# A change to a kernel

A Trainium2 kernel in raw Bass. Each change is traced through the code before it is run; then its result is given, and at the end why.

## The inputs

From the reference program:

~~~python
kernel_name = 'mk_rec_standalone_d1_rec_r8_88d6e7'
~~~

The reference program's inputs, by name, type and shape:

~~~text
r_visual: float32 [2048, 256]
r_user_id: int32 [2048]
r_hour: int32 [2048]
r_scale: float32 [2048, 1]
r_gender: int32 [2048]
r_age: int32 [2048]
r_attribute: int32 [2048]
L0_rec_user_emb: float32 [125000, 64]
L0_rec_hour_emb: float32 [24, 64]
L0_rec_gender_emb: float32 [2, 64]
L0_rec_age_emb: float32 [8, 64]
L0_rec_attr_emb: float32 [40, 64]
L0_rec_visu_w: float32 [64, 256]
L0_rec_visu_b: float32 [64]
L0_rec_fm_w: float32 [2, 125074]
L0_rec_fm_b: float32 [2]
L0_rec_w1: float32 [512, 384]
L0_rec_b1: float32 [512]
L0_rec_w2: float32 [512, 512]
L0_rec_b2: float32 [512]
L0_rec_w3: float32 [2, 512]
L0_rec_b3: float32 [2]
~~~

## The kernel

This version passes the check below. Parts that the changes do not touch are left out, as marked.

~~~python
import concourse.bass as bass
from concourse import mybir
from contextlib import ExitStack
P = 128
ROWS = 2048
GROUP = 256
TILES_PER_GROUP = GROUP // P
GROUPS = ROWS // GROUP
TILES = ROWS // P
EMB = 64
VIS = 256
HIDDEN = 512
HALF = HIDDEN // 2
KT = HIDDEN // P
FIELD_SIZES = (24, 2, 8, 40)
LOOKUP = sum(FIELD_SIZES)
BIAS_ROWS = 2
ROWS_A = LOOKUP + BIAS_ROWS
ROWS_B = LOOKUP - FIELD_SIZES[0]
USERS = 125000
VOCAB = USERS + LOOKUP
TAB_COLS = 2 * EMB + 4
SMALL = 4
REST_COLS = EMB + SMALL
FM_COLS = TAB_COLS + REST_COLS
TAIL = TILES - 2 * TILES_PER_GROUP
ALONE = TILES - 2
FOLD_COLS = 2 * P
EARLY_COLS = FOLD_COLS + 3
VISW_COLS = 2 * EMB + 1
ADDED_TILES = 2
def rec_program(nc, visual, user_ids, lookup_inputs, scale_cols, user_emb, fm_user, hidden1_w, fold_w,
                early_in_dram, visu_w, identity, bias1, lookup_tables, w2, out_rows, out):
    fp32 = mybir.dt.float32
    fp32r = mybir.dt.float32r
    bf16 = mybir.dt.bfloat16
    i32 = mybir.dt.int32
    ALU = mybir.AluOpType
    ACT = mybir.ActivationFunctionType
    AX = mybir.AxisListType.X
    ctx = ExitStack()
    with ctx:
        def sb(name, shape, dt=fp32):
            return ctx.enter_context(nc.sbuf_tensor(name, shape, dt))
        def pb(name, shape, dt=fp32):
            return ctx.enter_context(nc.psum_tensor(name, shape, dt))
        def sem(name):
            return ctx.enter_context(nc.semaphore(name))
        def r(ap):
            return ap.bitcast(fp32r)
        ids = sb("ids", [P, TILES], i32)
        lookup_in = sb("lookup_in", [P, GROUPS, 2, GROUP], i32)
        scale_c = sb("scale_c", [P, TILES])
        vis_in = sb("vis_in", [P, GROUPS, 2, GROUP])
        early = sb("early", [P, EARLY_COLS])
        fold_t = early[:, 0:FOLD_COLS].rearrange("p (n r) -> p n r", n=2)
        code_of = early[:, FOLD_COLS:FOLD_COLS + 1]
        sign_of = early[:, FOLD_COLS + 1:FOLD_COLS + 2]
        rest_of = early[:, FOLD_COLS + 2:FOLD_COLS + 3]
        visw_in = sb("visw_in", [P, VISW_COLS])
        visw = visw_in[:, 0:2 * EMB].rearrange("p (k d) -> p k d", k=2)
# ... lines 62 to 85 left out
        emb_idx = sb("emb_idx", [P, TILES], i32)
        fm_idx = sb("fm_idx", [P, TILES], i32)
        user_rows = sb("user_rows", [P, TILES, EMB])
        fm_rows = sb("fm_rows", [P, TILES, 2])
        scale_signed = sb("scale_signed", [P, 2, GROUP])
        scale_part = sb("scale_part", [P, 2, GROUP])
        hot_scaled = sb("hot_scaled", [P, 2, GROUP])
        hot = sb("hot", [P, 2, GROUP])
        vis_hi = sb("vis_hi", [P, 2, 2, GROUP])
        vis_lo = sb("vis_lo", [P, 2, 2, GROUP])
        vis_rest = sb("vis_rest", [P, GROUP])
        xa_hi = sb("xa_hi", [P, 2, GROUP])
        xa_lo = sb("xa_lo", [P, 2, GROUP])
        h_hi = sb("h_hi", [P, 2, KT, GROUP])
        h_lo = sb("h_lo", [P, 2, KT, GROUP])
        face_scaled = sb("face_scaled", [P, 2, TILES_PER_GROUP, EMB])
        fm_sum = sb("fm_sum", [P, TILES, EMB])
        fm_small = sb("fm_small", [P, TILES, SMALL + REST_COLS])
        small = sb("small", [P, TILES, SMALL])
        fm_rest = sb("fm_rest", [P, TILES, EMB])
        fm_total = sb("fm_total", [P, TILES, EMB])
        fm_sq = sb("fm_sq", [P, TILES, EMB])
        norm_out = sb("norm_out", [P, TILES, EMB])
        total_out = sb("total_out", [P, TILES - TAIL, EMB])
        sum_sq = sb("sum_sq", [P, TILES])
        user_norm = sb("user_norm", [P, TILES])
        scale2 = sb("scale2", [P, TILES])
        norms = sb("norms", [P, 4, TILES])
        base_lin = sb("base_lin", [P, TILES, 2])
        base = sb("base", [P, TILES, 2])
        hidden2 = sb("hidden2", [P, ADDED_TILES, HIDDEN])
        dot_sink = sb("dot_sink", [P, 4, HIDDEN])
        w3_diff = sb("w3_diff", [P, HIDDEN])
        mlp = sb("mlp", [P, TILES, 2])
        half_dots = sb("half_dots", [P, 2])
        last_base = sb("last_base", [P, 2])
        logits = sb("logits", [P, ALONE, 2])
        top = sb("top", [P, ALONE])
        shifted = sb("shifted", [P, ALONE, 2])
        expd = sb("expd", [P, TILES, 2])
        denom = sb("denom", [P, TILES])
        inv = sb("inv", [P, TILES])
        negated = sb("negated", [P, 2, 2])
        lowest = sb("lowest", [P, 2])
        probs = sb("probs", [P, TILES, 2])
# ... lines 131 to 172 left out
        plain_ready = sem("plain_ready")
# ... lines 174 to 176 left out
        vis_lo_done = sem("vis_lo_done")
        vis_ready = sem("vis_ready")
        vis_rest_done = sem("vis_rest_done")
        vis_summed = sem("vis_summed")
        xa_ready = sem("xa_ready")
        xa_hi_done = sem("xa_hi_done")
        xa_lo_done = sem("xa_lo_done")
        h_ready = sem("h_ready")
        first_ready = sem("first_ready")
        first_hi_done = sem("first_hi_done")
        first_lo_done = sem("first_lo_done")
        h_hi_done = sem("h_hi_done")
        h_lo_done = sem("h_lo_done")
        fm_ready = sem("fm_ready")
        fm_face_done = sem("fm_face_done")
        fm_taken = sem("fm_taken")
        l2_ready = sem("l2_ready")
        l2_seeded = sem("l2_seeded")
        user_norm_done = sem("user_norm_done")
        users_added = sem("users_added")
        totals_ready = sem("totals_ready")
        squares_ready = sem("squares_ready")
        sum_sq_done = sem("sum_sq_done")
        half_done = sem("half_done")
        base_done = sem("base_done")
        logits_shifted = sem("logits_shifted")
        exp_done = sem("exp_done")
        early_logits = sem("early_logits")
        early_top = sem("early_top")
        early_sums = sem("early_sums")
        early_inv = sem("early_inv")
        alone_low = sem("alone_low")
        alone_exp = sem("alone_exp")
        probs_done = sem("probs_done")
        def tiles(g):
            return slice(g * TILES_PER_GROUP, (g + 1) * TILES_PER_GROUP)
        def codes(g):
            return lookup_in[:, g, 0, :]
        def scales(g):
            return lookup_in[:, g, 1, :].bitcast(fp32)
        def fold_bank(half):
            return (ps_fm, ps_l2[2])[half][:, 0:HALF]
        def xa_bank(g):
            return ps_fm if g == 1 else ps_xa
        def inputs_of(g):
            return xa_bank(g)[:, GROUP:2 * GROUP]
        def first_bank(m):
            return ps_h[m][:, 0, :] if m < 2 else ps_l2[3][:, (m - 2) * GROUP:(m - 1) * GROUP]
        def first_part(n):
            return (ps_h[n][:, 0, :], slice(n, n + 1)) if n < 2 else (ps_l2[3][:], slice(2, 4))
        def last_half(half):
            return ps_l2[(3, 0)[half]][:, half * HALF:(half + 1) * HALF]
        block = ctx.enter_context(nc.Block())
        @block.sync
        def _(sp):
            def group_in(g):
                sp.dma_start(vis_in[:, g], visual[:, g]).then_inc(visual_in[g], 16)
                sp.dma_start(lookup_in[:, g], lookup_inputs[:, g]).then_inc(lookups_in[g], 16)
            def w2_chunk(k):
                sp.dma_start(w2_raw[:, k, :], w2[:, k, :]).then_inc(w2_in[k], 16)
# ... lines 237 to 245 left out
            w2_chunk(1)
            w2_chunk(2)
            w2_chunk(3)
            sp.dma_start(lookup_in[:, 1], lookup_inputs[:, 1]).then_inc(lookups_in[1], 16)
            sp.dma_start(tab[:], lookup_tables).then_inc(tab_in, 16)
            sp.dma_start(scale_c[:], scale_cols).then_inc(scale_c_in, 16)
            sp.dma_start(out_b[:], out_rows.rearrange("(a j) n -> a j n", a=1)
                         .to_broadcast([P, 3, HIDDEN])).then_inc(out_rows_in, 16)
            for g in range(2, GROUPS):
                group_in(g)
            sp.wait_ge(probs_done, 3)
            sp.dma_start(out, probs[:]).then_inc(out_done, 16)
            sp.wait_ge(out_done, 16)
        @block.gpsimd
        def _(pool):
            def gather_users(lo, hi):
                for t in range(lo, hi):
                    nc.gpsimd.indirect_dma_start(
                        out=user_rows[:, t, :], out_offset=None, in_=user_emb,
                        in_offset=bass.IndirectOffsetOnAxis(ap=emb_idx[:, t:t + 1], axis=0),
                    ).then_inc(user_in[t // TILES_PER_GROUP], 16)
            def add_rest(ts, count):
                nc.gpsimd.tensor_tensor(out=fm_rest[:, ts, :], in0=fm_small[:, ts, SMALL:SMALL + EMB],
                                        in1=user_rows[:, ts, :], op=ALU.add).then_inc(users_added, 1)
                pool.wait_ge(users_added, count)
            nc.gpsimd.memset(fold_bias[:], 0.0).then_inc(bias_zeroed, 1)
            pool.wait_ge(emb_idx_ready, 1)
            gather_users(0, 4)
            pool.wait_ge(w2_in[KT - 1], 16)
            gather_users(4, TILES)
            pool.wait_ge(fm_idx_ready, 1)
            for t in range(TILES):
                nc.gpsimd.indirect_dma_start(
                    out=fm_rows[:, t, :], out_offset=None, in_=fm_user,
                    in_offset=bass.IndirectOffsetOnAxis(ap=fm_idx[:, t:t + 1], axis=0),
                ).then_inc(fm_rows_in, 16)
            for g in range(GROUPS):
                pool.wait_ge(user_in[g], 16 * TILES_PER_GROUP)
            pool.wait_ge(fm_taken, GROUPS - 2)
            add_rest(slice(0, TAIL), 1)
            nc.gpsimd.tensor_tensor(out=fm_total[:, 0:TAIL, :], in0=fm_sum[:, 0:TAIL, :],
                                    in1=fm_rest[:, 0:TAIL, :], op=ALU.add).then_inc(totals_ready, 1)
            pool.wait_ge(totals_ready, 1)
            nc.gpsimd.tensor_tensor(out=fm_sq[:, 0:TAIL, :], in0=fm_total[:, 0:TAIL, :],
                                    in1=fm_total[:, 0:TAIL, :], op=ALU.mult).then_inc(squares_ready, 1)
            for g in range(GROUPS - 2, GROUPS):
                pool.wait_ge(fm_face_done, g + 1)
                add_rest(tiles(g), g - (GROUPS - 2) + 2)
                pool.wait_ge(fm_taken, g + 1)
                nc.gpsimd.tensor_tensor(out=fm_total[:, tiles(g), :], in0=fm_sum[:, tiles(g), :],
                                        in1=fm_rest[:, tiles(g), :], op=ALU.add).then_inc(totals_ready, 1)
            both = lambda x: x.rearrange("p (t a) -> p t a", a=1).to_broadcast([P, ALONE, 2])
            pool.wait_ge(dots_done, ALONE)
            pool.wait_ge(base_done, 1)
            nc.gpsimd.tensor_tensor(out=logits[:], in0=mlp[:, 0:ALONE, :], in1=base[:, 0:ALONE, :],
                                    op=ALU.add).then_inc(early_logits, 1)
            pool.wait_ge(early_top, 1)
            nc.gpsimd.tensor_tensor(out=shifted[:], in0=logits[:], in1=both(top[:]),
                                    op=ALU.subtract).then_inc(logits_shifted, 1)
            pool.wait_ge(exp_done, 1)
            nc.gpsimd.tensor_tensor(out=denom[:, 0:ALONE], in0=expd[:, 0:ALONE, 0], in1=expd[:, 0:ALONE, 1],
                                    op=ALU.add).then_inc(early_sums, 1)
            pool.wait_ge(early_inv, 1)
            nc.gpsimd.tensor_tensor(out=probs[:, 0:ALONE, :], in0=expd[:, 0:ALONE, :], in1=both(inv[:, 0:ALONE]),
                                    op=ALU.mult).then_inc(probs_done, 1)
        @block.scalar
        def _(act):
            def round_scale(g, parity):
                act.wait_ge(lookups_in[g], 16)
                if g >= 2:
                    act.wait_ge(scale_merged, g - 1)
                nc.scalar.activation(scale_signed[:, parity, :].bitcast(fp32r), scales(g), ACT.Copy,
                                     scale=sign_of).then_inc(scale_rounded, 1)
            def visual_hi(g, parity):
                act.wait_ge(visual_in[g], 16)
                nc.scalar.activation(r(vis_hi[:, parity, :, :]), vis_in[:, g], ACT.Copy).then_inc(vis_hi_done, 1)
            def projection_rest(g):
                act.wait_ge(vis_ready, g + 1)
                if g >= 1:
                    act.wait_ge(vis_summed, g)
                nc.scalar.activation(vis_rest[EMB:P, :], xa_bank(g)[0:EMB, 0:GROUP],
                                     ACT.Copy).then_inc(vis_rest_done, 1)
            def inputs_hi(g, parity):
                act.wait_ge(xa_ready, g + 1)
                act.wait_ge(vis_summed, g + 1)
                nc.scalar.activation(r(xa_hi[:, parity, :]), inputs_of(g), ACT.Identity,
                                     bias=visb).then_inc(xa_hi_done, 1)
            def fm_scale(g, parity):
                act.wait_ge(fm_ready, g + 1)
                ps = ps_fm[:, 0:TILES_PER_GROUP * FM_COLS].rearrange("p (t c) -> p t c", c=FM_COLS)
                nc.scalar.activation(fm_small[:, tiles(g), :], ps[:, :, 2 * EMB:FM_COLS], ACT.Copy)
                for t in range(TILES_PER_GROUP):
                    tile = g * TILES_PER_GROUP + t
                    last = nc.scalar.activation(face_scaled[:, parity, t, :], ps[:, t, 0:EMB], ACT.Copy,
                                                scale=scale_c[:, tile:tile + 1])
                last.then_inc(fm_face_done, 1)
            def user_norms(g):
                act.wait_ge(user_in[g], 16 * TILES_PER_GROUP)
                for t in range(g * TILES_PER_GROUP, (g + 1) * TILES_PER_GROUP):
                    last = nc.scalar.activation(norm_out[:, t, :], user_rows[:, t, :], ACT.Square,
                                                accum_out=user_norm[:, t:t + 1])
                last.then_inc(user_norm_done, 1)
            def total_norms(g):
                act.wait_ge(totals_ready, g - (GROUPS - 2) + 2)
                for t in range(g * TILES_PER_GROUP, (g + 1) * TILES_PER_GROUP):
                    last = nc.scalar.activation(total_out[:, t - TAIL, :], fm_total[:, t, :], ACT.Square,
                                                accum_out=sum_sq[:, t:t + 1])
                last.then_inc(sum_sq_done, 1)
            def hidden_hi(g, parity, j):
                act.wait_ge(h_ready, (g - 1) * 2 + j + 1)
                nc.scalar.activation(r(h_hi[:, parity, 2 * j:2 * j + 2, :]), ps_h[j][:],
                                     ACT.Relu).then_inc(h_hi_done, 1)
            def first_hi(n):
                bank, ks = first_part(n)
                act.wait_ge(first_ready, n + 1)
                nc.scalar.activation(r(h_hi[:, 0, ks, :]).rearrange("p k r -> p (k r)"), bank,
                                     ACT.Relu).then_inc(first_hi_done, 1)
            def seed(tile):
                if tile >= 4:
                    act.wait_ge(dots_done, tile - 3)
                elif tile == 2:
                    act.wait_ge(fold_lo_done, 2)
                else:
                    act.wait_ge(first_lo_done, 3)
                nc.scalar.activation(ps_l2[tile % 4][:], b2_b, ACT.Copy).then_inc(l2_seeded, 1)
            def fold_half_hi(half):
                act.wait_ge(fold_done, half + 1)
                hc = slice(half * HALF, (half + 1) * HALF)
                nc.scalar.activation(r(fold_hi[:, hc]), fold_bank(half), ACT.Copy).then_inc(fold_hi_done, 1)
            def w2_split(k):
                act.wait_ge(w2_in[k], 16)
                nc.scalar.activation(r(w2_hi[:, k, :]), w2_raw[:, k, :], ACT.Copy).then_inc(w2_hi_done[k], 1)
            act.wait_ge(bias_zeroed, 1)
            nc.scalar.dma_start(fold_bias[LOOKUP:LOOKUP + 1, :], bias1).then_inc(bias_in, 16)
            act.wait_ge(early_in, 16)
            nc.scalar.activation(fold_t[EMB:P, 0, :], fold_t[EMB:P, 0, :], ACT.Tanh)
            nc.scalar.activation(fold_t[:, 1, :], fold_t[:, 1, :], ACT.Tanh).then_inc(tables_tanh, 1)
            act.wait_ge(visw_in_done, 16)
            nc.scalar.activation(r(visw_hi), visw, ACT.Copy).then_inc(visw_hi_done, 1)
            fold_half_hi(0)
# ... lines 386 to 388 left out
            projection_rest(0)
            act.wait_ge(w1_in, 16)
            nc.scalar.activation(r(w1_hi[:]), w1_raw[:], ACT.Copy).then_inc(w1_hi_done, 1)
            visual_hi(1, 1)
# ... lines 393 to 402 left out
            inputs_hi(1, 1)
            act.wait_ge(tab_in, 16)
            nc.scalar.activation(tab[:, 0:EMB], tab[:, 0:EMB], ACT.Tanh).then_inc(act_step, 1)
            act.wait_ge(act_step, 1)
            nc.scalar.activation(norm_sink[:, 0, :], tab[0:ROWS_A, EMB:2 * EMB], ACT.Square,
                                 accum_out=tab[0:ROWS_A, 2 * EMB + 2:2 * EMB + 3])
            nc.scalar.activation(norm_sink[:, 1, :], tab[0:ROWS_A, 0:EMB], ACT.Square,
                                 accum_out=tab[0:ROWS_A, 2 * EMB + 3:2 * EMB + 4]).then_inc(act_step, 1)
            act.wait_ge(act_step, 2)
            nc.scalar.activation(r(tab_all[:, 0:TAB_COLS]), tab[:], ACT.Copy, scale=sign_of).then_inc(tab_signed, 1)
            visual_hi(2, 0)
            act.wait_ge(out_rows_in, 16)
            seed(2)
            hidden_hi(1, 1, 0)
            round_scale(2, 0)
            hidden_hi(1, 1, 1)
            projection_rest(2)
            seed(3)
            user_norms(0)
            for g in range(1, GROUPS - 2):
                parity = g % 2
                inputs_hi(g + 1, 1 - parity)
                visual_hi(g + 2, parity)
                round_scale(g + 2, parity)
                if g == 1:
                    act.wait_ge(scale_c_in, 16)
                    fm_scale(0, 0)
                else:
                    seed(2 * g + 3)
                    fm_scale(g, parity)
                    seed(2 * g + 4)
                hidden_hi(g + 1, 1 - parity, 0)
                if g == 1:
                    seed(4)
                hidden_hi(g + 1, 1 - parity, 1)
                projection_rest(g + 2)
                if g == 1:
                    fm_scale(1, 1)
                    seed(5)
                    seed(6)
                user_norms(g)
            inputs_hi(GROUPS - 1, 1)
            seed(TILES - 1)
            fm_scale(GROUPS - 2, 0)
            seed(TILES)
            user_norms(GROUPS - 2)
            user_norms(GROUPS - 1)
            fm_scale(GROUPS - 1, 1)
            hidden_hi(GROUPS - 1, 1, 0)
            hidden_hi(GROUPS - 1, 1, 1)
            total_norms(GROUPS - 2)
            total_norms(GROUPS - 1)
            act.wait_ge(logits_shifted, 1)
            nc.scalar.activation(expd[:, 0:ALONE, :], shifted[:], ACT.Exp).then_inc(exp_done, 1)
            for n in range(2):
                act.wait_ge(alone_low, n + 1)
                nc.scalar.activation(expd[:, ALONE + n, :], negated[:, n, :], ACT.Exp, bias=lowest[:, n:n + 1],
                                     scale=-1.0, accum_out=denom[:, ALONE + n:ALONE + n + 1]).then_inc(alone_exp, 1)
        @block.vector
        def _(dve):
            linked = [0]
            def link(ins):
                linked[0] += 1
                ins.then_inc(dve_step, 1)
                dve.wait_ge(dve_step, linked[0])
            def merge_scale(g, parity):
                dve.wait_ge(scale_rounded, g + 1)
                nc.vector.scalar_tensor_tensor(out=scale_part[:, parity, :], in0=scales(g), scalar=rest_of,
                                               in1=scale_signed[:, parity, :], op0=ALU.mult,
                                               op1=ALU.add).then_inc(scale_merged, 1)
            def plain_hot(g, parity):
                nc.vector.tensor_scalar(r(hot[:, parity, :]), codes(g), code_of, None,
                                        ALU.is_equal).then_inc(plain_ready, 1)
            def scaled_hot(g, parity):
                dve.wait_ge(scale_merged, g + 1)
                nc.vector.scalar_tensor_tensor(out=r(hot_scaled[:, parity, :]), in0=codes(g), scalar=code_of,
                                               in1=scale_part[:, parity, :], op0=ALU.is_equal,
                                               op1=ALU.mult).then_inc(hots_ready, 1)
            def make_hots(g, parity):
                merge_scale(g, parity)
                plain_hot(g, parity)
                scaled_hot(g, parity)
            def visual_lo(g, parity):
                dve.wait_ge(vis_hi_done, g + 1)
                nc.vector.tensor_tensor(r(vis_lo[:, parity, :, :]), vis_in[:, g], vis_hi[:, parity, :, :],
                                        ALU.subtract).then_inc(vis_lo_done, 1)
            def sum_projection(g):
                dve.wait_ge(vis_rest_done, g + 1)
                nc.vector.tensor_tensor(out=inputs_of(g)[EMB:P, :], in0=xa_bank(g)[EMB:P, 0:GROUP],
                                        in1=vis_rest[EMB:P, :], op=ALU.add).then_inc(vis_summed, 1)
            def inputs_lo(g, parity):
                dve.wait_ge(xa_hi_done, g + 1)
                nc.vector.scalar_tensor_tensor(out=r(xa_lo[:, parity, :]), in0=inputs_of(g), scalar=visb,
                                               in1=xa_hi[:, parity, :], op0=ALU.add,
                                               op1=ALU.subtract).then_inc(xa_lo_done, 1)
            def hidden_lo(g, parity, j):
                dve.wait_ge(h_hi_done, (g - 1) * 2 + j + 1)
                nc.vector.scalar_tensor_tensor(out=r(h_lo[:, parity, 2 * j:2 * j + 2, :]), in0=ps_h[j][:],
                                               scalar=0.0, in1=h_hi[:, parity, 2 * j:2 * j + 2, :],
                                               op0=ALU.max, op1=ALU.subtract).then_inc(h_lo_done, 1)
            def first_lo(n):
                bank, ks = first_part(n)
                dve.wait_ge(first_hi_done, n + 1)
                nc.vector.scalar_tensor_tensor(out=r(h_lo[:, 0, ks, :]).rearrange("p k r -> p (k r)"), in0=bank,
                                               scalar=0.0, in1=h_hi[:, 0, ks, :].rearrange("p k r -> p (k r)"),
                                               op0=ALU.max, op1=ALU.subtract).then_inc(first_lo_done, 1)
            def fm_take(g, parity):
                dve.wait_ge(fm_face_done, g + 1)
                ps = ps_fm[:, 0:TILES_PER_GROUP * FM_COLS].rearrange("p (t c) -> p t c", c=FM_COLS)
                nc.vector.tensor_tensor(out=fm_sum[:, tiles(g), :], in0=ps[:, :, EMB:2 * EMB],
                                        in1=face_scaled[:, parity, :, :], op=ALU.add).then_inc(fm_taken, 1)
            def output_dots(tile):
                dve.wait_ge(l2_ready, tile + 1)
                rows = ps_l2[tile % 4][:]
                if tile < ADDED_TILES:
                    link(nc.vector.tensor_tensor(out=hidden2[:, tile, :], in0=rows, in1=b2_b, op=ALU.add))
                    rows = hidden2[:, tile, :]
                nc.vector.scalar_tensor_tensor(
                    out=dot_sink[:, tile % 4, :], in0=rows, scalar=0.0, in1=w3_diff[:], op0=ALU.max, op1=ALU.mult,
                    accum_out=mlp[:, tile, 0:1]).then_inc(dots_done, 1)
            def fold_half_lo(half):
                dve.wait_ge(fold_hi_done, half + 1)
                hc = slice(half * HALF, (half + 1) * HALF)
                nc.vector.tensor_tensor(r(fold_lo[:, hc]), fold_bank(half), fold_hi[:, hc],
                                        ALU.subtract).then_inc(fold_lo_done, 1)
            def w2_rest(k):
                dve.wait_ge(w2_hi_done[k], 1)
                nc.vector.tensor_tensor(r(w2_lo[:, k, :]), w2_raw[:, k, :], w2_hi[:, k, :],
                                        ALU.subtract).then_inc(w2_lo_done[k], 1)
# ... lines 532 to 535 left out
            for n, (size, idx, ready) in enumerate(((USERS, emb_idx, emb_idx_ready), (VOCAB, fm_idx, fm_idx_ready))):
                link(nc.vector.tensor_scalar(id_neg[:, n, :], ids[:], 0.0, float(size), ALU.is_lt, ALU.mult))
                link(nc.vector.tensor_tensor(id_wrap[:, n, :], id_neg[:, n, :], ids[:], ALU.add))
                nc.vector.tensor_scalar(idx[:], id_wrap[:, n, :], 0.0, float(size - 1), ALU.max,
                                        ALU.min).then_inc(ready, 1)
# ... lines 541 to 549 left out
            visual_lo(0, 0)
            merge_scale(0, 0)
            scaled_hot(0, 0)
            fold_half_lo(1)
            sum_projection(0)
# ... lines 555 to 565 left out
            sum_projection(1)
            merge_scale(1, 1)
            scaled_hot(1, 1)
            inputs_lo(1, 1)
            plain_hot(0, 0)
            plain_hot(1, 1)
            visual_lo(2, 0)
            dve.wait_ge(tab_signed, 1)
            nc.vector.scalar_tensor_tensor(out=r(tab_all[:, 0:EMB]), in0=tab[:, 0:EMB], scalar=rest_of,
                                           in1=tab_all[:, 0:EMB], op0=ALU.mult, op1=ALU.add).then_inc(tab_done, 1)
            nc.vector.tensor_tensor(r(tab_all[:, TAB_COLS:FM_COLS]), tab[:, EMB:TAB_COLS],
                                    tab_all[:, EMB:TAB_COLS], ALU.subtract).then_inc(tab_done, 1)
            hidden_lo(1, 1, 0)
            hidden_lo(1, 1, 1)
            sum_projection(2)
            merge_scale(2, 0)
            scaled_hot(2, 0)
            for g in range(1, GROUPS - 2):
                parity = g % 2
                inputs_lo(g + 1, 1 - parity)
                if g == 1:
                    dve.wait_ge(out_rows_in, 16)
                    link(nc.vector.tensor_tensor(w3_diff[:], w3_b[:, 0, :], w3_b[:, 1, :], ALU.subtract))
                    visual_lo(3, 1)
                    fm_take(0, 0)
                    plain_hot(2, 0)
                    output_dots(0)
                    output_dots(1)
                else:
                    output_dots(2 * g)
                    visual_lo(g + 2, parity)
                    fm_take(g, parity)
                    make_hots(g + 2, parity)
                hidden_lo(g + 1, 1 - parity, 0)
                hidden_lo(g + 1, 1 - parity, 1)
                sum_projection(g + 2)
                if g == 1:
                    fm_take(1, 1)
                    make_hots(3, 1)
                    output_dots(2)
                output_dots(2 * g + 1)
            inputs_lo(GROUPS - 1, 1)
            fm_take(GROUPS - 2, 0)
            dve.wait_ge(squares_ready, 1)
            link(nc.vector.reduce_sum(sum_sq[:, 0:TAIL], fm_sq[:, 0:TAIL, :], axis=AX))
            output_dots(TILES - 4)
            fm_take(GROUPS - 1, 1)
            hidden_lo(GROUPS - 1, 1, 0)
            hidden_lo(GROUPS - 1, 1, 1)
            dve.wait_ge(scale_c_in, 16)
            nc.vector.tensor_tensor(scale2[:], scale_c[:], scale_c[:], ALU.mult)
            dve.wait_ge(fm_rows_in, 16 * TILES)
            link(nc.vector.tensor_tensor(small[:], fm_small[:, :, 0:SMALL],
                                         fm_small[:, :, SMALL + EMB:SMALL + REST_COLS], ALU.add))
            nc.vector.tensor_tensor(base_lin[:], small[:, :, 0:2], fm_rows[:], ALU.add)
            dve.wait_ge(user_norm_done, GROUPS)
            link(nc.vector.tensor_tensor(norms[:, 0, :], user_norm[:], small[:, :, 2], ALU.add))
            link(nc.vector.tensor_tensor(norms[:, 1, :], scale2[:], small[:, :, 3], ALU.mult))
            link(nc.vector.tensor_tensor(norms[:, 2, :], norms[:, 0, :], norms[:, 1, :], ALU.add))
            dve.wait_ge(sum_sq_done, 2)
            link(nc.vector.tensor_tensor(norms[:, 3, :], sum_sq[:], norms[:, 2, :], ALU.subtract))
            for j in range(2):
                last = nc.vector.scalar_tensor_tensor(out=base[:, :, j], in0=norms[:, 3, :], scalar=0.5,
                                                      in1=base_lin[:, :, j], op0=ALU.mult, op1=ALU.add)
            last.then_inc(base_done, 1)
            output_dots(TILES - 3)
            def alone_shift(n, added):
                link(nc.vector.scalar_tensor_tensor(out=negated[:, n, :], in0=mlp[:, ALONE + n, :], scalar=-1.0,
                                                    in1=added, op0=ALU.mult, op1=ALU.subtract))
                nc.vector.tensor_tensor(lowest[:, n:n + 1], negated[:, n, 0:1], negated[:, n, 1:2],
                                        ALU.min).then_inc(alone_low, 1)
            def alone_probs(n):
                dve.wait_ge(alone_exp, n + 1)
                link(nc.vector.reciprocal(inv[:, ALONE + n:ALONE + n + 1], denom[:, ALONE + n:ALONE + n + 1]))
                nc.vector.tensor_scalar(probs[:, ALONE + n, :], expd[:, ALONE + n, :],
                                        inv[:, ALONE + n:ALONE + n + 1], None,
                                        ALU.mult).then_inc(probs_done, 1)
            output_dots(ALONE)
            dve.wait_ge(early_logits, 1)
            nc.vector.tensor_tensor(top[:], logits[:, :, 0], logits[:, :, 1], ALU.max).then_inc(early_top, 1)
            dve.wait_ge(dots_done, ALONE + 1)
            alone_shift(0, base[:, ALONE, :])
            for half in range(2):
                hc = slice(half * HALF, (half + 1) * HALF)
                if half:
                    dve.wait_ge(early_sums, 1)
                    nc.vector.reciprocal(inv[:, 0:ALONE], denom[:, 0:ALONE]).then_inc(early_inv, 1)
                    dve.wait_ge(half_done, 1)
                    link(nc.vector.tensor_tensor(last_base[:], base[:, TILES - 1, :], half_dots[:], ALU.add))
                dve.wait_ge(l2_ready, TILES - 1 + half + 1)
                nc.vector.scalar_tensor_tensor(
                    out=dot_sink[:, 3, hc], in0=last_half(half), scalar=0.0, in1=w3_diff[:, hc],
                    op0=ALU.max, op1=ALU.mult,
                    accum_out=(mlp[:, TILES - 1, 0:1] if half else half_dots[:, 0:1])).then_inc(half_done, 1)
            dve.wait_ge(half_done, 2)
# ... lines 661 to 664 left out
        def _(pe):
            def project(g, parity):
                passes = [(x, k) for x in (vis_hi, vis_lo) for k in range(2)]
                for n, (x, k) in enumerate(passes):
                    if n == 0:
                        pe.wait_ge(vis_hi_done, g + 1)
                    elif n == 2:
                        pe.wait_ge(vis_lo_done, g + 1)
                    last = nc.tensor.matmul(xa_bank(g)[:, 0:GROUP], r(visw_both[:, k, :]), r(x[:, parity, k, :]),
                                            start=(n == 0), stop=(n == len(passes) - 1))
                last.then_inc(vis_ready, 1)
            def transpose_users(g):
                pe.wait_ge(user_in[g], 16 * TILES_PER_GROUP)
                pe.wait_ge(vis_rest_done, g + 1)
                for t in range(TILES_PER_GROUP):
                    last = nc.tensor.matmul(inputs_of(g)[0:EMB, t * P:(t + 1) * P],
                                            user_rows[:, g * TILES_PER_GROUP + t, :], ident[:],
                                            start=True, stop=True, is_transpose=True)
                last.then_inc(xa_ready, 1)
            def layer1_tables(m, parity, start=True):
                o = ps_h[m // 2][:, m % 2, :]
                mc = slice(m * P, (m + 1) * P)
                nc.tensor.matmul(o, r(fold_hi[:, mc]), r(hot_scaled[:, parity, :]), start=start, stop=False)
                nc.tensor.matmul(o, r(fold_lo[0:ROWS_A, mc]), r(hot_scaled[0:ROWS_A, parity, :]),
                                 start=False, stop=False)
            def layer1_hi(m, parity):
                o = ps_h[m // 2][:, m % 2, :]
                mc = slice(m * P, (m + 1) * P)
                nc.tensor.matmul(o, r(w1_hi[:, mc]), r(xa_hi[:, parity, :]), start=False, stop=False)
                nc.tensor.matmul(o, r(w1_lo[:, mc]), r(xa_hi[:, parity, :]), start=False, stop=False)
            def layer1_lo(m, parity, stop=True):
                last = nc.tensor.matmul(ps_h[m // 2][:, m % 2, :], r(w1_hi[:, m * P:(m + 1) * P]),
                                        r(xa_lo[:, parity, :]), start=False, stop=stop)
                if m % 2 == 1:
                    last.then_inc(h_ready, 1)
            def layer1(g, parity):
                pe.wait_ge(hots_ready, g + 1)
                pe.wait_ge(xa_lo_done, g + 1)
                for m in range(KT):
                    layer1_tables(m, parity)
                    layer1_hi(m, parity)
                    layer1_lo(m, parity)
            def lookups(g, parity):
                pe.wait_ge(plain_ready, g + 1)
                if g >= 1:
                    pe.wait_ge(fm_taken, g)
                for t in range(TILES_PER_GROUP):
                    o = ps_fm[:, t * FM_COLS:(t + 1) * FM_COLS]
                    h = r(hot[:, parity, t * P:(t + 1) * P])
                    last = nc.tensor.matmul(o, h, r(tab_all[:]), start=True, stop=True)
                last.then_inc(fm_ready, 1)
            def layer2(g, parity, t, users=None):
                tile = 2 * g + t
                if tile >= ADDED_TILES:
                    pe.wait_ge(l2_seeded, tile - ADDED_TILES + 1)
                o = ps_l2[tile % 4][:]
                tc = slice(t * P, (t + 1) * P)
                for k in range(KT):
                    if t == 0 and k % 2 == 0:
# ... lines 724 to 727 left out
                    nc.tensor.matmul(o, hi, r(w2_lo[:, k, :]), start=False, stop=False, skip_group_check=True)
                    last = nc.tensor.matmul(o, r(h_lo[:, parity, k, tc]), r(w2_hi[:, k, :]), start=False,
                                            stop=(k == KT - 1), skip_group_check=True)
                    if k == 0 and users is not None:
                        transpose_users(users)
                last.then_inc(l2_ready, 1)
            def first_layer2():
                for k in range(KT):
                    part = min(k, 2) + 1
                    pe.wait_ge(first_hi_done, part)
                    pe.wait_ge(w2_hi_done[k], 1)
                    for t in range(TILES_PER_GROUP):
                        nc.tensor.matmul(ps_l2[t][:], r(h_hi[:, 0, k, t * P:(t + 1) * P]), r(w2_hi[:, k, :]),
                                         start=(k == 0), stop=False)
                    pe.wait_ge(first_lo_done, part)
                    for t in range(TILES_PER_GROUP):
                        nc.tensor.matmul(ps_l2[t][:], r(h_lo[:, 0, k, t * P:(t + 1) * P]), r(w2_hi[:, k, :]),
                                         start=False, stop=False)
                transpose_users(1)
                for k in range(KT):
                    pe.wait_ge(w2_lo_done[k], 1)
                    for t in range(TILES_PER_GROUP):
                        last = nc.tensor.matmul(ps_l2[t][:], r(h_hi[:, 0, k, t * P:(t + 1) * P]), r(w2_lo[:, k, :]),
                                                start=False, stop=(k == KT - 1))
                        if k == KT - 1:
                            last.then_inc(l2_ready, 1)
            def last_layer2(half):
                pe.wait_ge(l2_seeded, TILES - ADDED_TILES + half)
                hc = slice(half * HALF, (half + 1) * HALF)
                tc = slice(P, 2 * P)
                o = last_half(half)
                for k in range(KT):
                    hi = r(h_hi[:, 1, k, tc])
                    nc.tensor.matmul(o, hi, r(w2_hi[:, k, hc]), start=False, stop=False, skip_group_check=True)
                    nc.tensor.matmul(o, hi, r(w2_lo[:, k, hc]), start=False, stop=False, skip_group_check=True)
                    last = nc.tensor.matmul(o, r(h_lo[:, 1, k, tc]), r(w2_hi[:, k, hc]), start=False,
                                            stop=(k == KT - 1), skip_group_check=True)
                last.then_inc(l2_ready, 1)
            def keep_warm(count, bank):
                for _ in range(count):
                    last = nc.tensor.matmul(bank, warm[:, 0:P], warm[:], start=True, stop=True)
                return last
            pe.wait_ge(warm_zeroed, 1)
# ... lines 771 to 776 left out
            for half in range(2):
                hc = slice(half * HALF, (half + 1) * HALF)
                for n in range(2):
                    last = nc.tensor.matmul(fold_bank(half), fold_t[:, n, :], fold_w_sb[:, n, hc], start=False,
                                            stop=(n == 1), skip_group_check=True)
                last.then_inc(fold_done, 1)
            keep_warm(3, ps_l2[0][:])
            pe.wait_ge(visw_lo_done, 1)
# ... lines 785 to 804 left out
            for m in range(KT):
# ... lines 806 to 812 left out
                if m != 2:
                    last.then_inc(first_ready, 1)
            first_layer2()
            layer1(1, 1)
# ... lines 817 to 839 left out
def kernel(r_visual, r_user_id, r_hour, r_scale, r_gender, r_age, r_attribute, L0_rec_user_emb,
# ... lines 841 to 908 left out
    aps = [nc.dram_tensor(name, a.shape, mybir.dt.from_np(a.dtype), kind="ExternalInput").ap()
           for name, a in arrays.items()]
    out = nc.dram_tensor("out", (P, TILES, 2), mybir.dt.float32, kind="ExternalOutput").ap()
# ... lines 912 to 915 left out
~~~

## The check

Each version is built for the chip and then run in the instruction-level simulator with its race detector on. The run must end, and the outputs must be finite and agree with the reference within bounds. A version can fail by a data race, a semaphore race, a deadlock, NaN or inf, wrong values, a read of memory that it has not written, or a refusal by the build. The simulator fills memory that was never written with NaN and refuses most reads of bytes that still belong to an earlier tile.

## Change 1, to the kernel above

~~~diff
--- before.py
+++ after.py
@@ -23,7 +23,6 @@
 SMALL = 4
 REST_COLS = EMB + SMALL
 FM_COLS = TAB_COLS + REST_COLS
-TAIL = TILES - 2 * TILES_PER_GROUP
 ALONE = TILES - 2
 FOLD_COLS = 2 * P
 EARLY_COLS = FOLD_COLS + 3
@@ -37,7 +36,6 @@
     i32 = mybir.dt.int32
     ALU = mybir.AluOpType
     ACT = mybir.ActivationFunctionType
-    AX = mybir.AxisListType.X
     ctx = ExitStack()
     with ctx:
         def sb(name, shape, dt=fp32):
@@ -104,9 +102,8 @@
         small = sb("small", [P, TILES, SMALL])
         fm_rest = sb("fm_rest", [P, TILES, EMB])
         fm_total = sb("fm_total", [P, TILES, EMB])
-        fm_sq = sb("fm_sq", [P, TILES, EMB])
         norm_out = sb("norm_out", [P, TILES, EMB])
-        total_out = sb("total_out", [P, TILES - TAIL, EMB])
+        total_out = sb("total_out", [P, TILES, EMB])
         sum_sq = sb("sum_sq", [P, TILES])
         user_norm = sb("user_norm", [P, TILES])
         scale2 = sb("scale2", [P, TILES])
@@ -195,7 +192,6 @@
         user_norm_done = sem("user_norm_done")
         users_added = sem("users_added")
         totals_ready = sem("totals_ready")
-        squares_ready = sem("squares_ready")
         sum_sq_done = sem("sum_sq_done")
         half_done = sem("half_done")
         base_done = sem("base_done")
@@ -264,10 +260,6 @@
                         out=user_rows[:, t, :], out_offset=None, in_=user_emb,
                         in_offset=bass.IndirectOffsetOnAxis(ap=emb_idx[:, t:t + 1], axis=0),
                     ).then_inc(user_in[t // TILES_PER_GROUP], 16)
-            def add_rest(ts, count):
-                nc.gpsimd.tensor_tensor(out=fm_rest[:, ts, :], in0=fm_small[:, ts, SMALL:SMALL + EMB],
-                                        in1=user_rows[:, ts, :], op=ALU.add).then_inc(users_added, 1)
-                pool.wait_ge(users_added, count)
             nc.gpsimd.memset(fold_bias[:], 0.0).then_inc(bias_zeroed, 1)
             pool.wait_ge(emb_idx_ready, 1)
             gather_users(0, 4)
@@ -281,16 +273,10 @@
                 ).then_inc(fm_rows_in, 16)
             for g in range(GROUPS):
                 pool.wait_ge(user_in[g], 16 * TILES_PER_GROUP)
-            pool.wait_ge(fm_taken, GROUPS - 2)
-            add_rest(slice(0, TAIL), 1)
-            nc.gpsimd.tensor_tensor(out=fm_total[:, 0:TAIL, :], in0=fm_sum[:, 0:TAIL, :],
-                                    in1=fm_rest[:, 0:TAIL, :], op=ALU.add).then_inc(totals_ready, 1)
-            pool.wait_ge(totals_ready, 1)
-            nc.gpsimd.tensor_tensor(out=fm_sq[:, 0:TAIL, :], in0=fm_total[:, 0:TAIL, :],
-                                    in1=fm_total[:, 0:TAIL, :], op=ALU.mult).then_inc(squares_ready, 1)
-            for g in range(GROUPS - 2, GROUPS):
                 pool.wait_ge(fm_face_done, g + 1)
-                add_rest(tiles(g), g - (GROUPS - 2) + 2)
+                nc.gpsimd.tensor_tensor(out=fm_rest[:, tiles(g), :], in0=fm_small[:, tiles(g), SMALL:SMALL + EMB],
+                                        in1=user_rows[:, tiles(g), :], op=ALU.add).then_inc(users_added, 1)
+                pool.wait_ge(users_added, g + 1)
                 pool.wait_ge(fm_taken, g + 1)
                 nc.gpsimd.tensor_tensor(out=fm_total[:, tiles(g), :], in0=fm_sum[:, tiles(g), :],
                                         in1=fm_rest[:, tiles(g), :], op=ALU.add).then_inc(totals_ready, 1)
@@ -346,9 +332,9 @@
                                                 accum_out=user_norm[:, t:t + 1])
                 last.then_inc(user_norm_done, 1)
             def total_norms(g):
-                act.wait_ge(totals_ready, g - (GROUPS - 2) + 2)
+                act.wait_ge(totals_ready, g + 1)
                 for t in range(g * TILES_PER_GROUP, (g + 1) * TILES_PER_GROUP):
-                    last = nc.scalar.activation(total_out[:, t - TAIL, :], fm_total[:, t, :], ACT.Square,
+                    last = nc.scalar.activation(total_out[:, t, :], fm_total[:, t, :], ACT.Square,
                                                 accum_out=sum_sq[:, t:t + 1])
                 last.then_inc(sum_sq_done, 1)
             def hidden_hi(g, parity, j):
@@ -428,8 +414,11 @@
                     act.wait_ge(scale_c_in, 16)
                     fm_scale(0, 0)
                 else:
+                    if g == 2:
+                        seed(6)
                     seed(2 * g + 3)
                     fm_scale(g, parity)
+                    total_norms(g - 2)
                     seed(2 * g + 4)
                 hidden_hi(g + 1, 1 - parity, 0)
                 if g == 1:
@@ -439,12 +428,13 @@
                 if g == 1:
                     fm_scale(1, 1)
                     seed(5)
-                    seed(6)
                 user_norms(g)
             inputs_hi(GROUPS - 1, 1)
+            fm_scale(GROUPS - 2, 0)
             seed(TILES - 1)
-            fm_scale(GROUPS - 2, 0)
             seed(TILES)
+            total_norms(GROUPS - 4)
+            total_norms(GROUPS - 3)
             user_norms(GROUPS - 2)
             user_norms(GROUPS - 1)
             fm_scale(GROUPS - 1, 1)
@@ -594,11 +584,14 @@
                 else:
                     output_dots(2 * g)
                     visual_lo(g + 2, parity)
+                    merge_scale(g + 2, parity)
+                    scaled_hot(g + 2, parity)
                     fm_take(g, parity)
-                    make_hots(g + 2, parity)
                 hidden_lo(g + 1, 1 - parity, 0)
                 hidden_lo(g + 1, 1 - parity, 1)
                 sum_projection(g + 2)
+                if g > 1:
+                    plain_hot(g + 2, parity)
                 if g == 1:
                     fm_take(1, 1)
                     make_hots(3, 1)
@@ -606,8 +599,6 @@
                 output_dots(2 * g + 1)
             inputs_lo(GROUPS - 1, 1)
             fm_take(GROUPS - 2, 0)
-            dve.wait_ge(squares_ready, 1)
-            link(nc.vector.reduce_sum(sum_sq[:, 0:TAIL], fm_sq[:, 0:TAIL, :], axis=AX))
             output_dots(TILES - 4)
             fm_take(GROUPS - 1, 1)
             hidden_lo(GROUPS - 1, 1, 0)
@@ -622,7 +613,7 @@
             link(nc.vector.tensor_tensor(norms[:, 0, :], user_norm[:], small[:, :, 2], ALU.add))
             link(nc.vector.tensor_tensor(norms[:, 1, :], scale2[:], small[:, :, 3], ALU.mult))
             link(nc.vector.tensor_tensor(norms[:, 2, :], norms[:, 0, :], norms[:, 1, :], ALU.add))
-            dve.wait_ge(sum_sq_done, 2)
+            dve.wait_ge(sum_sq_done, GROUPS)
             link(nc.vector.tensor_tensor(norms[:, 3, :], sum_sq[:], norms[:, 2, :], ALU.subtract))
             for j in range(2):
                 last = nc.vector.scalar_tensor_tensor(out=base[:, :, j], in0=norms[:, 3, :], scalar=0.5,
~~~

### Trace

1. Hunks in order.
 - `TAIL`, `AX`, `fm_sq`, `squares_ready` go; `total_out` grows to `TILES` tiles.
 - Pool: `add_rest`, the 12-tile add and the square go; a per-group loop over `fm_rest`, `fm_total` with `users_added`, `totals_ready` replaces them.
 - `total_norms` waits `g + 1` and indexes `total_out[:, t, :]`.
 - Scalar: `seed(6)` moves from trip g=1 to the start of the `else` at g=2; `total_norms(g - 2)` is added after `fm_scale(g)`; `fm_scale(GROUPS - 2, 0)` moves before `seed(TILES - 1)`; `total_norms(4)`, `total_norms(5)` follow `seed(TILES)`.
 - Vector: `make_hots` is split; `merge_scale` and `scaled_hot` go before `fm_take(g)`, `plain_hot` after `sum_projection(g + 2)`; the `squares_ready` wait and `reduce_sum` go; `sum_sq_done` is awaited at `GROUPS`.

2. Sizes and names. GROUPS=8, TILES=16, the old TAIL=12. `fm_sq` frees 16·64·4 = 4096 bytes per partition; `total_out` grows from 4 to 16 tiles, 3072 bytes. Net use falls by 1024 bytes. Every printed use of the removed names is removed too; `make_hots` survives for `make_hots(3, 1)`.

3. Pool loop. At g=0 it waits `user_in[0]` at 32 (two gathers of 16), then `fm_face_done` 1. The first instruction of `fm_scale` writes `fm_small[:, tiles(g), :]`, and the increment sits on the last scaling of the same call. The Trainium skill states that ScalarE's queue is strict FIFO, so group 0's small columns precede that increment. `users_added` rises by one per trip and is awaited at g+1: 1, 4 at g=3, 8 at g=7. `fm_taken` g+1 covers `fm_sum`. Each trip increments `totals_ready` once, ending at 8. All operands are SBUF tensors, legal for an engine without PSUM access. The `users_added` wait between the two adds covers the second add's read of `fm_rest` after the first add's write. The removed wait on `totals_ready` guarded only the removed square.

4. Are all columns of `sum_sq` written before use? `reduce_sum` used to fill columns 0..11. Now trips g=2,3,4,5 call `total_norms(0)`, (1), (2), (3); then (4), (5), and at the end (6), (7). Eight calls, sixteen columns, eight increments. `dve.wait_ge(sum_sq_done, GROUPS)` precedes the read into `norms[:, 3, :]`. `act.wait_ge(totals_ready, g + 1)` matches step 3's count, with Pool the only incrementer. The result is the same sum of squares of the same `fm_total`.

5. Could `total_norms` inside the Scalar loop close a cycle? At g=2, `total_norms(0)` needs Pool's group 0: `fm_face_done` 1 and `fm_taken` 1, from trip g=1's `fm_scale(0, 0)` and `fm_take(0, 0)`. Pool's earlier waits are on id arithmetic, `w2_in` and gathers, none fed by later Scalar work. At g=5, `total_norms(3)` needs `fm_taken` 4: `fm_take(3)` in Vector's trip g=3. The later `total_norms(5)` needs `fm_take(5)` in Vector's trip g=5, which waits on `fm_scale(5)`, `output_dots(10)` and work for groups already issued. `hidden_hi` sits behind them but is not among their inputs. No cycle.

6. Is the seed order kept? `l2_seeded` counts by position. Order now: 2, 3, 4, 5, then at g=2: 6, 7, 8; g=3: 9, 10; g=4: 11, 12; g=5: 13, 14; then 15, 16. Tile 6 is still the fifth seed, as `layer2` expects (`tile - ADDED_TILES + 1` = 5). `seed(6)` waits `dots_done` 3, so `ps_l2[2]` has been read by `output_dots(2)`.

7. Does anything ahead of `seed(6)` now need tile 6? Ahead come `user_norms(1)`, `inputs_hi(3, 1)`, `visual_hi(4)`, `round_scale(4)`. `inputs_hi(3)` needs `xa_ready` 4, the transposes of group 3. The tensor engine's main order is left out, but `xa_hi` of group 3 feeds `layer1(3)`, whose hidden rows feed `layer2(3, ...)`, tile 6. The transposes therefore had to precede tile 6 in the original as well, since that original also needed them as data for tile 6. `round_scale(4)` needs `scale_merged` 3, from `merge_scale(2)`. Closed by data dependence.

8. `fm_scale(6)` ahead of `seed(15)`. It needs `fm_ready` 7, hence `plain_ready` 7 and `fm_taken` 6. `plain_hot(6)` is in Vector's trip g=4 and `fm_take(5)` in g=5. Might the tensor queue stop at tile 15 before `lookups(6)`? Tile 15 uses `h_hi` of group 7, and `hidden_hi(7)` follows `fm_scale(7)`, which needs `lookups(7)`, which needs `fm_taken` 7. So tile 15 comes after. `seed(16)` needs `dots_done` 13, `output_dots(12)`, behind `fm_take(6)`, which now has its `fm_scale(6)` even earlier.

9. Is `hot_scaled[parity]` overwritten while `layer1(g)` reads it, now that `fm_take(g)` no longer comes first? Before it Vector runs `output_dots(2 * g)`, waiting `l2_ready` 2g+1: 5 at g=2, 11 at g=5. That increment is `layer2(g, 0)`'s last matmul, whose inputs come from `layer1(g)`; the Trainium skill states matmuls complete in program order. Likewise Vector's own earlier `hidden_lo(g, ...)` followed `h_ready`. Ordered.

10. `merge_scale(g + 2)` and `scaled_hot(g + 2)` now adjoin. The wait `scale_merged` at g+3 stands between them, so `scale_part` is not read stale. `merge_scale` needs `round_scale(g + 2)`, which Scalar issues before `fm_scale(g)`; the inserted `seed(6)` comes after round 4. `fm_take` after it cannot block.

11. `plain_hot(g + 2)` rewrites `hot[parity]`, read by `lookups(g)`. It still follows `fm_take(g)`, whose `fm_face_done` g+1 follows `fm_ready` g+1. Counter order: 0, 1, 2, 3, then 4..7 in trips 2..5, intact.

12. Could the later `plain_hot` starve `project` and so hang? It follows `sum_projection(g + 2)`, which needs `project(g + 2)`. If `lookups(g + 2)` stood before that on the tensor queue, there would be a cycle. But `lookups(g + 2)` also waits `fm_taken` g+2, made by `fm_take(g + 1)` in the next Vector trip, which already follows `sum_projection(g + 2)`. In the passing order `lookups(4)` thus cannot precede `project(4)`; the move adds no new constraint.

13. The removed `squares_ready` wait on Vector: what else leaned on it? The reads of `fm_small` for `small` follow `fm_take(7)`, which waits `fm_face_done` 8. `user_norm` has its own wait at 8. `link` counts itself at build time, so one fewer link shifts both sides alike.

14. Weighing. The riskiest new access is the earlier write of `hot_scaled[parity]`, closed by `dve.wait_ge(l2_ready, tile + 1)` in `output_dots(2 * g)`. The riskiest order is the later `plain_hot`, closed by `pe.wait_ge(fm_taken, g)`. The tensor engine's loop is left out, but these arguments rest on data and waits that are printed. The forecast is a pass.

Verdict before the run: it passes the check (chance of passing: 91 in 100).

### Result

The version passed the check. It also gave the right result on a Trainium2 chip.

## Why change 1 passed

A near version failed with a data race:

~~~text
RaceCondition: Single-core race (core 0)
WRITE(hot) without proper synchronization with prior op READ(hot) which is PE instruction #168, but this WRITE is only synchronized with PE instructions through #167.
Prior Instruction I-1001 :  PE Matmult wait:S[fm_taken]>=2 out=[dt.float32@ps_fm_set:[[512, 128], [1, 200]]] in=[dt.float32r@tab_all_set:[[200, 128], [1, 200]], dt.float32r@hot_set:[[512, 128], [1, 128]]] start_tensor_calc=True stop_tensor_calc=True tile_size=(128, 128) tile_position=(0, 0) 
[cut]
~~~

From that version to this one:

~~~diff
--- before.py
+++ after.py
@@ -585,9 +585,12 @@
                     output_dots(2 * g)
                     visual_lo(g + 2, parity)
-                    make_hots(g + 2, parity)
+                    merge_scale(g + 2, parity)
+                    scaled_hot(g + 2, parity)
                     fm_take(g, parity)
                 hidden_lo(g + 1, 1 - parity, 0)
                 hidden_lo(g + 1, 1 - parity, 1)
                 sum_projection(g + 2)
+                if g > 1:
+                    plain_hot(g + 2, parity)
                 if g == 1:
                     fm_take(1, 1)
~~~

The easiest place to break was `hot[:, parity, :]`. `plain_hot(g + 2, parity)` overwrites the half that the matmuls of `lookups(g, parity)` read. What orders the write is `fm_take(g, parity)`: it waits `fm_face_done` g+1, `fm_scale` raises that after waiting `fm_ready` g+1, and `fm_ready` is incremented by the last matmul of `lookups(g)`.

The near version ran `make_hots(g + 2, parity)`, which includes `plain_hot`, before `fm_take(g, parity)`. The message names a write of `hot` against a PE matmul that waits `fm_taken>=2`; by `pe.wait_ge(fm_taken, g)` that is `lookups(2)`, so the write is likely `plain_hot(4, 0)` in trip g=2. At that point Vector had waited only on `xa_hi_done` 4, `l2_ready` 5, `vis_hi_done` 5 and, in `merge_scale`, `scale_rounded` 5 in that trip, none of which covers those matmuls.

The passing version keeps only `merge_scale` and `scaled_hot` ahead of `fm_take`. `scaled_hot` rewrites `hot_scaled`, whose reader `layer1(g)` is already covered by `output_dots(2 * g)` waiting `l2_ready` 2g+1. `plain_hot` now comes after `fm_take`. The rule comes from the code's semaphores and the message: a rewrite of a tile that another engine reads needs a wait that its last reader's completion feeds.

The trace in hindsight. The deciding step is 11: it follows `fm_face_done` back to `fm_ready` for `hot`. Step 9 closes the companion write to `hot_scaled`. Step 14 calls the earlier `hot_scaled` write the riskiest access; the near run failed on `hot` instead, though step 11 had closed that. Steps 7, 8 and 12 infer the tensor queue's order, which is left out, from data dependences and printed waits; the pass settles their doubts about a hang in the simulator, and the chip run gave the right result too.

To carry over. When a helper that rewrites double-buffered tiles is split or moved across a consumer step, check for each tile separately which wait, fed by that tile's own last reader, still precedes the write.
